# A change to a kernel

A Trainium2 kernel in Tile. Each change is traced through the code before it is run; then its result is given, and at the end why.

## The inputs

From the reference program:

~~~python
kernel_name = 'mk_xattn_ffn_d2_seqx_r8_9b742b'
~~~

The reference program's inputs, by name, type and shape:

~~~text
x: float32 [128, 64, 128]
ctx_1024: float32 [128, 64, 128]
mask_SxS2_ik0: int32 [64, 64]
mask_Bx1x1xS2_if1: int32 [128, 1, 1, 64]
L0_xattn_Wq: float32 [128, 128]
L0_xattn_bq: float32 [128]
L0_xattn_Wk: float32 [128, 128]
L0_xattn_bk: float32 [128]
L0_xattn_Wv: float32 [128, 128]
L0_xattn_bv: float32 [128]
L0_xattn_Wo: float32 [128, 128]
L0_xattn_bo: float32 [128]
L0_ffn_Wr: float32 [8, 128]
L0_ffn_Wqkv: float32 [8, 128, 384]
L0_ffn_Wo: float32 [8, 128, 128]
L1_xattn_sa_wq: float32 [128, 128]
L1_xattn_sa_bq: float32 [128]
L1_xattn_sa_wk: float32 [128, 128]
L1_xattn_sa_bk: float32 [128]
L1_xattn_sa_wv: float32 [128, 128]
L1_xattn_sa_bv: float32 [128]
L1_xattn_sa_wo: float32 [128, 128]
L1_xattn_sa_bo: float32 [128]
L1_xattn_ca_wq: float32 [128, 128]
L1_xattn_ca_bq: float32 [128]
L1_xattn_ca_wk: float32 [128, 128]
L1_xattn_ca_bk: float32 [128]
L1_xattn_ca_wv: float32 [128, 128]
L1_xattn_ca_bv: float32 [128]
L1_xattn_ca_wo: float32 [128, 128]
L1_xattn_ca_bo: float32 [128]
L1_xattn_ff_w1: float32 [128, 512]
L1_xattn_ff_b1: float32 [512]
L1_xattn_ff_w2: float32 [512, 128]
L1_xattn_ff_b2: float32 [128]
L1_xattn_g1: float32 [128]
L1_xattn_b1: float32 [128]
L1_xattn_g2: float32 [128]
L1_xattn_b2: float32 [128]
L1_xattn_g3: float32 [128]
L1_xattn_b3: float32 [128]
L1_ffn_router_w: float32 [16, 128]
L1_ffn_bias: float32 [16]
L1_ffn_gate_w: float32 [16, 128, 128]
L1_ffn_up_w: float32 [16, 128, 128]
L1_ffn_down_w: float32 [16, 128, 128]
L1_ffn_sh_gate_w: float32 [128, 256]
L1_ffn_sh_up_w: float32 [128, 256]
L1_ffn_sh_down_w: float32 [256, 128]
~~~

## The kernel

This version passes the check below. Parts that the changes do not touch are left out, as marked.

~~~python
import math
from contextlib import ExitStack, contextmanager
import numpy as np
import concourse.bass as bass
import concourse.tile as tile
from concourse import mybir
from concourse.masks import make_identity
from concourse._compat import with_exitstack
F32 = mybir.dt.float32
I32 = mybir.dt.int32
AF = mybir.ActivationFunctionType
ALU = mybir.AluOpType
AX = mybir.AxisListType
PSUM = bass.MemoryType.PSUM
DRAM = bass.MemoryType.DRAM
P = 128
S = 64
NB = 8
CH = NB * S
T = CH // P
NH = 16
HD = P // NH
NP = NH // 2
NR = 4
E0 = 8
KT = 8
ROT = 64
E1 = 16
NG, TKG, TOPK = 4, 2, 4
EPG = E1 // NG
NEG = -1.0e30
HUGE = 3.0e38
VECS = [
    "L0_xattn_bq", "L0_xattn_bk", "L0_xattn_bv",
# ... lines 35 to 38 left out
ROWS = [
    "L0_xattn_bo", "L1_xattn_sa_bo", "L1_xattn_ca_bo", "L1_xattn_ff_b2",
    "L1_xattn_g1", "L1_xattn_b1", "L1_xattn_g2", "L1_xattn_b2", "L1_xattn_g3", "L1_xattn_b3",
]
MATS = [
    "L0_xattn_Wq", "L0_xattn_Wk", "L0_xattn_Wv", "L0_xattn_Wo",
    "L1_xattn_sa_wq", "L1_xattn_sa_wk", "L1_xattn_sa_wv", "L1_xattn_sa_wo",
    "L1_xattn_ca_wq", "L1_xattn_ca_wk", "L1_xattn_ca_wv", "L1_xattn_ca_wo",
]
C_M4, C_BM, C_RK, C_COS, C_SIN, C_TRI, C_END = 0, 4, 132, 134, 198, 262, 518
def rearranged(a, pattern, **sizes):
    sides = []
    for side in pattern.split("->"):
        groups, inside = [], False
        for w in side.replace("(", " ( ").replace(")", " ) ").split():
            if w in "()":
                inside = w == "("
                groups += [[]] if inside else []
            elif inside:
                groups[-1].append(w)
            else:
                groups.append([w])
        sides.append(groups)
    left, right = sides
    for g, n in zip(left, a.shape):
        known = math.prod(sizes[w] for w in g if w in sizes)
        sizes.update({w: n // known for w in g if w not in sizes})
    names = [w for g in left for w in g]
    a = a.reshape([sizes[w] for w in names]).transpose([names.index(w) for g in right for w in g])
    return a.reshape([math.prod(sizes[w] for w in g) for g in right])
class Banks:
    def __init__(self, pool, slots):
        self.tile, self.slots = pool.tile, slots
class Buf:
    def __init__(self, pool, shape, name, tag, slots, dtype, real=None, turn=None):
        self.name, self.turn, self.line = name, turn, False
        self.pool, self.shape, self.tag, self.slots, self.dtype, self.real = pool, shape, tag, slots, dtype, real
        self.writers, self.readers, self.left, self.free_at, self.slot = [], [], 0, 0.0, None
class View:
    def __init__(self, buf, shadow, steps=()):
        self.buf, self.shadow, self.steps = buf, shadow, steps
    def __getitem__(self, k):
        return View(self.buf, self.shadow[k], self.steps + (("__getitem__", (k,), {}),))
    def rearrange(self, pattern, **kw):
        return View(self.buf, rearranged(self.shadow, pattern, **kw), self.steps + (("rearrange", (pattern,), kw),))
    def unsqueeze(self, i):
        return View(self.buf, np.expand_dims(self.shadow, i), self.steps + (("unsqueeze", (i,), {}),))
    def to_broadcast(self, shape):
        return View(self.buf, np.broadcast_to(self.shadow, shape), self.steps + (("to_broadcast", (shape,), {}),))
    def place(self):
        v = self.buf.real
        for name, args, kw in self.steps:
            v = getattr(v, name)(*args, **kw)
        return v
def elements(v):
    shape = v.shadow.shape if isinstance(v, View) else v.shape
    return math.prod(shape[1:])
def large(v):
    if isinstance(v, View):
        return not isinstance(v.buf.pool, Banks) and elements(v) > 1
    return hasattr(v, "shape") and elements(v) > 1
class Op:
    def __init__(self, n, engine, chunk):
        self.n, self.engine, self.chunk = n, engine, chunk
        self.calls, self.us, self.late, self.mode = [], 0.0, 0.1, None
        self.deps, self.then, self.waits, self.ready, self.start, self.end = set(), [], 0, 0.0, 0.0, 0.0
        self.bufs, self.news, self.line_up, self.done = [], [], [], False
class Plan:
    def __init__(self, tc, window, prompt=(), pace=0):
        self.prompt, self.pace = prompt, pace
        self.tc, self.nc, self.window = tc, tc.nc, window
        self.ops, self.chunk, self.group = [], 0, None
        self.tags, self.turns = {}, {}
        nc = tc.nc
        self.V, self.A, self.G, self.T, self.Y = (
            Recorder(self, e, n) for e, n in ((nc.vector, "V"), (nc.scalar, "A"), (nc.gpsimd, "G"), (nc.tensor, "T"), (nc.sync, "Y"))
        )
    def new(self, pool, shape, name, slots=None, dtype=F32, tag=None, in_turn=False):
        tag = name if tag is None else tag
        slots = pool.slots[tag] if isinstance(pool, Banks) else slots
        turn = None
        if in_turn:
            turn = self.turns.setdefault(tag, [0, 0])
            turn[0] += 1
            turn = (turn, turn[0])
        return View(Buf(pool, shape, name, tag, slots, dtype, turn=turn), np.broadcast_to(np.int8(0), shape))
    def held(self, tile):
        return View(Buf(None, list(tile.shape), None, None, 0, None, tile), np.broadcast_to(np.int8(0), list(tile.shape)))
    @contextmanager
    def one(self, us=None, line_up=()):
        self.group = []
        yield
        calls, self.group = self.group, None
        op = self._add(calls, us)
        op.line_up = [v.buf for v in line_up]
        for b in op.line_up:
            b.line = True
    def record(self, engine, eng, method, args, kw):
        call = (engine, eng, method, args, kw)
        if self.group is not None:
            self.group.append(call)
        else:
            self._add([call], None)
# ... lines 142 to 148 left out
        for engine, _, method, args, kw in calls:
# ... lines 150 to 180 left out
    def free_slots(self, b):
        return self.tags.setdefault((id(b.pool), b.tag), [0.0] * b.slots)
    def leaves(self, op, b):
        return all(
            all(d.done or b in d.bufs for d in x.deps) and all(min(self.free_slots(n)) < math.inf for n in x.news)
            for x in op.then if b in x.bufs
        )
    def run(self):
# ... lines 189 to 265 left out
        for op in order:
            for b in op.news:
                b.real = b.pool.tile(b.shape, b.dtype, name=b.name, tag=f"{b.tag}.{b.slot}", bufs=1)
# ... lines 269 to 274 left out
class Recorder:
    def __init__(self, plan, eng, name):
        self.plan, self.eng, self.name = plan, eng, name
    def __getattr__(self, method):
        return lambda *args, **kw: self.plan.record(self.name, self.eng, method, args, kw)
def duration(engine, method, out, args, kw):
    n = elements(out)
    if engine == "T":
# ... lines 283 to 286 left out
        one = max(0.00084 * n, 0.00087 * max(m, 64))
# ... lines 288 to 291 left out
    ins = [v for v in (*args[1:], *kw.values()) if hasattr(v, "shape") or isinstance(v, View)]
    n = max([n, *map(elements, ins)])
    if engine == "A":
        scaled = hasattr(kw.get("scale"), "shape") or isinstance(kw.get("scale"), View)
        return (0.35 if scaled else 0.06) + n * 0.00083, 0.2, None
    if engine == "V":
        return 0.06 + n / 960 + (0.12 if method == "tensor_scalar" and len(ins) == 3 and n > P else 0.0), 0.15, None
    if kw.get("op") == ALU.pow or ALU.pow in args:
        return 1.0, 0.1, None
    whole = [v for v in ins if isinstance(v, View) and not any(k[0] == "to_broadcast" for k in v.steps)]
    return 0.1 + n * (0.0023 if len(whole) > 1 and min(map(elements, whole)) == n else 0.0019), 0.1, None
@with_exitstack
def two_layers(ctx: ExitStack, tc: tile.TileContext, a: dict, out: bass.AP):
    nc = tc.nc
    n_seq = a["x"].shape[0]
    NCH = n_seq // NB
    const = ctx.enter_context(tc.tile_pool(name="const", bufs=1))
    kept = ctx.enter_context(tc.tile_pool(name="kept", bufs=1, space=DRAM))
    ident = const.tile([P, P], F32, name="ident")
    make_identity(nc, ident)
    cst = const.tile([P, C_END], F32, name="cst")
    nc.sync.dma_start(out=cst, in_=a["consts"])
    vec = const.tile([P, len(VECS) + 4], F32, name="vec")
    nc.sync.dma_start(out=vec, in_=a["vecs"])
    col = {n: vec[:, i : i + 1] for i, n in enumerate(VECS)}
    ff_b1 = [vec[:, len(VECS) + i : len(VECS) + i + 1] for i in range(4)]
    mats = const.tile([P, len(MATS), P], F32, name="mats")
    nc.scalar.dma_start(out=mats, in_=a["mats"].rearrange("m i o -> i m o"))
    mat = {n: mats[:, i, :] for i, n in enumerate(MATS)}
    rows_t = const.tile([P, len(ROWS), P], F32, name="rows_t")
    nc.scalar.dma_start(out=rows_t, in_=a["rows"].unsqueeze(0).to_broadcast([P, len(ROWS), P]))
    row = {n: rows_t[:, i, :] for i, n in enumerate(ROWS)}
    over_t = lambda r: r.unsqueeze(1).to_broadcast([P, T, P])
    ones = const.tile([P, S], F32, name="ones")
    nc.vector.memset(ones, 1.0)
    powers = const.tile([P, 4], F32, name="powers")
    for i, v in enumerate((-0.5, 0.5, 1.0e-5, -1.0)):
        nc.vector.memset(powers[:, i : i + 1], v)
    x_mid = [kept.tile([P, T, P], F32, name=f"xm{c}", tag=f"xm{c}") for c in range(NCH)]
    c_mid = [kept.tile([P, CH], F32, name=f"cm{c}", tag=f"cm{c}") for c in range(NCH)]
    def normed(pl, src, sb, affine=False, role="", n=3):
        V, A, G = pl.V, pl.A, pl.G
        st = pl.new(sb, [P, T, 6], "ln_st", 2, tag="ln_st" + role)
        mv = pl.new(sb, [P, T, 2], "ln_mv", 2, tag="ln_mv" + role)
        for t in range(T):
            V.bn_stats(st[:, t], src[:, t])
        for t in range(T):
            V.bn_aggr(mv[:, t], st[:, t])
        rs = pl.new(sb, [P, T], "ln_rs", 2, tag="ln_rs" + role)
        same = lambda i: powers[:, i : i + 1].to_broadcast([P, T])
        if affine:
            G.tensor_tensor(rs, mv[:, :, 1], same(1), ALU.pow)
            G.tensor_tensor(rs, rs, same(2), ALU.add)
            V.reciprocal(rs, rs)
        else:
            G.tensor_tensor(rs, mv[:, :, 1], same(2), ALU.add)
            G.tensor_tensor(rs, rs, same(0), ALU.pow)
        off = pl.new(sb, [P, T], "ln_off", 2, tag="ln_off" + role)
        G.tensor_tensor(off, mv[:, :, 0], rs, ALU.mult)
        G.tensor_tensor(off, off, same(3), ALU.mult)
        z = pl.new(sb, [P, T, P], "z", n, tag="z" + role)
        for t in range(T):
            A.activation(z[:, t], src[:, t], AF.Identity, bias=off[:, t : t + 1], scale=rs[:, t : t + 1])
        return z
    def turned(pl, src, sb, ps, tag, gamma=None, beta=None, dst=None, role="", n=2):
        p = pl.new(ps, [P, CH], "tr_ps", tag=tag)
        with pl.one():
            for t in range(T):
                pl.T.transpose(p[:, t * P : (t + 1) * P], src[:, t], ident)
        if dst is None:
            dst = pl.new(sb, [P, CH], "zT", n, tag="zT" + role)
        if gamma is None:
            pl.A.copy(dst, p)
        else:
            pl.V.tensor_scalar(dst, p, gamma, beta, ALU.mult, ALU.add)
        return dst
    V1 = HD + 1
    class Attention:
        def __init__(self, pl, pool, ps, n_v, n_kx, s, t, o="o"):
            one = pool("at1")
            self.pl, self.sb, self.ps, self.n_kx, self.s, self.t, self.o = pl, pool("at2"), ps, n_kx, s, t, o
            v_bd = [one.tile([P, NB, NP, 2 * V1], F32, name=f"v_bd{i}", tag=f"v_bd{i}") for i in range(n_v)]
# ... lines 374 to 379 left out
            for w in ("L0_xattn_", "L1_xattn_sa_", "L1_xattn_ca_"):
                self.bk[w] = one.tile([P, NR], F32, name=f"bk{len(self.bk)}", tag=f"bk{len(self.bk)}")
                nc.vector.tensor_scalar(self.bk[w], cst[:, C_M4 : C_M4 + NR], col[w + "bk"], None, ALU.mult)
            self.n = 0
        def run(self, c, zT, kvT, w, resid, dst, mask=None, role=""):
# ... lines 385 to 388 left out
            V, A, G, T_ = pl.V, pl.A, pl.G, pl.T
# ... lines 390 to 475 left out
    def biases(m, raw):
        nc.vector.tensor_copy(m, raw)
        nc.vector.tensor_scalar(m, m, 0.0, NEG, ALU.is_equal, ALU.mult)
    def query_key_mask(pool, src):
        raw = pool.tile([P, S], I32, name="qk_raw")
        for j in range(2):
            nc.sync.dma_start(out=raw[j * S : (j + 1) * S], in_=src)
        m = pool.tile([P, S], F32, name="qk_m")
        biases(m, raw)
        return lambda t: m.unsqueeze(1).unsqueeze(1).to_broadcast([P, 2, NR, S])
    def key_mask(pl, sb, c, src):
        raw = pl.new(sb, [P, T, S], "k_raw", 1, dtype=I32)
        two = src[c * NB : (c + 1) * NB].rearrange("(t j) k -> j t k", j=2)
        for j in range(2):
            pl.Y.dma_start(out=raw[j * S : (j + 1) * S], in_=two[j].unsqueeze(0).to_broadcast([S, T, S]))
        m = pl.new(sb, [P, T, S], "k_m", 2, in_turn=True)
        pl.V.tensor_copy(m, raw)
        pl.V.tensor_scalar(m, m, 0.0, NEG, ALU.is_equal, ALU.mult)
        return lambda t: m[:, t : t + 2].unsqueeze(2).to_broadcast([P, 2, NR, S])
    def routed_attention(x):
        NS = 2 * NB
        with ExitStack() as st:
            pool = lambda name, bufs=1, **kw: st.enter_context(tc.tile_pool(name=name, bufs=bufs, **kw))
            one, sb = pool("ra1"), pool("ra2")
            ps = banks(pool, a=4, b=4)
            pl = Plan(tc, 3)
            V, A, G, T_ = pl.V, pl.A, pl.G, pl.T
            wqkv = one.tile([P, E0, 3 * P], F32, name="wqkv")
            nc.sync.dma_start(out=wqkv, in_=a["L0_ffn_Wqkv"].rearrange("e i j -> i e j"))
            wo = one.tile([P, E0, P], F32, name="ra_wo")
            nc.scalar.dma_start(out=wo, in_=a["L0_ffn_Wo"].rearrange("e j i -> j e i"))
            wr = one.tile([P, 2 * P - E0], F32, name="wr")
            nc.vector.memset(wr, 0.0)
            nc.sync.dma_start(out=wr[:, P - E0 : P], in_=a["L0_ffn_WrT"])
            spread = one.tile([P, P, KT], F32, name="spread")
            nc.vector.tensor_copy(spread, ident.unsqueeze(2).to_broadcast([P, P, KT]))
            def route(g):
                z = [normed(pl, xs[2 * g + i], sb) for i in range(2)]
                zT = [turned(pl, t, sb, ps, "b") for t in z]
                psl = pl.new(ps, [P, S], "psl", tag="b")
                with pl.one():
                    for j in range(NS):
                        T_.matmul(
                            psl, lhsT=wr[:, P - E0 - E0 * j : 2 * P - E0 - E0 * j],
                            rhs=zT[j // NB][:, (j % NB) * S : (j % NB + 1) * S], start=j == 0, stop=j == NS - 1,
                        )
                rows = pl.new(sb, [P, 2, S], "rows", 2)
                sig = rows[:, 1, :]
                A.activation(sig, psl, AF.Sigmoid)
                top = pl.new(sb, [P, KT], "top", 1)
                V.max(out=top, in_=sig)
                left = pl.new(sb, [P, S], "left", 1)
                V.match_replace(out=left, in_to_replace=top, in_values=sig, imm_value=-1.0)
                taken = pl.new(sb, [P, S], "taken", 1)
                V.tensor_scalar(taken, left, 0.0, None, ALU.is_lt)
                cum = pl.new(sb, [P, S], "cum", 1)
                V.tensor_tensor_scan(cum, ones[:, :S], taken, 0.0, ALU.mult, ALU.add)
                V.tensor_tensor(rows[:, 0, :], cum, taken, ALU.mult)
                return z, rows
            def slots(t):
                return t.rearrange("p (e b r) -> p b e r", e=E0, b=NB)
            def natural(t):
                return t.rearrange("p (b e r) -> p b e r", e=E0, b=NB)
            xs = [pl.held(t) for t in x]
            na = lambda shape, name: pl.new(ps, shape, name, tag="a")
            nb = lambda shape, name: pl.new(ps, shape, name, tag="b")
            ns = lambda shape, name, n=2: pl.new(sb, shape, name, n)
            for c in range(NCH):
                pl.chunk = c
                if c % 2 == 0:
                    zs, rows = route(c // 2)
                z = zs[c % 2]
                psr = na([P, 4, 2, S], "psr")
                with pl.one():
                    for t in range(4):
                        at = (c % 2) * S + 16 * t
                        T_.matmul(
                            psr[:, t].rearrange("p u s -> p (u s)"),
                            lhsT=spread[:, at : at + 16, :].rearrange("p a r -> p (a r)"),
                            rhs=rows.rearrange("p u s -> p (u s)"), start=True, stop=True,
                        )
                hot = ns([P, 4, 2, S], "hot")
                for b2 in range(2):
                    V.tensor_scalar(
                        hot[:, :, b2, :], psr[:, :, 0, :], cst[:, C_RK + b2 : C_RK + b2 + 1], None, ALU.is_equal
                    )
                gated = ns([P, 4, 2, S], "gated")
                for b2 in range(2):
                    V.tensor_tensor(gated[:, :, b2, :], hot[:, :, b2, :], psr[:, :, 1, :], ALU.mult)
                psh = na([P, 4, P], "psh")
                with pl.one():
                    for t in range(4):
                        T_.transpose(psh[:, t], hot[:, t].rearrange("p u s -> p (u s)"), ident)
                hotT = ns([P, 4, P], "hotT")
                A.copy(hotT, psh)
                psg = na([P, CH], "psg")
                with pl.one():
                    for t in range(4):
                        T_.matmul(psg[:, t * P : (t + 1) * P], lhsT=z[:, t], rhs=hotT[:, t], start=True, stop=True)
                xg = ns([P, CH], "xg")
                V.tensor_copy(slots(xg), natural(psg))
                trig = []
                for name, at in (("cosg", C_COS), ("sing", C_SIN)):
                    pc = na([ROT, CH], f"ps_{name}")
                    T_.matmul(pc, lhsT=cst[:, at : at + ROT], rhs=hotT.rearrange("p t s -> p (t s)"), start=True, stop=True)
                    t = ns([ROT, CH], name)
                    V.tensor_copy(slots(t), natural(pc))
                    trig.append(t)
                rot = []
                for u in range(3):
                    p3 = na([P, CH], f"ps3{u}")
                    with pl.one():
                        for e in range(E0):
                            T_.matmul(
                                p3[:, e * S : (e + 1) * S], lhsT=wqkv[:, e, u * P : (u + 1) * P],
                                rhs=xg[:, e * S : (e + 1) * S], start=True, stop=True,
                            )
                    r = ns([P, CH], f"rot{u}")
                    if u == 2:
                        A.copy(r, p3)
                    else:
                        sw = ns([ROT, CH], f"sw{u}")
                        A.copy(sw[0 : ROT // 2], p3[ROT // 2 : ROT])
                        A.copy(sw[ROT // 2 : ROT], p3[0 : ROT // 2])
                        A.copy(r[ROT:P], p3[ROT:P])
                        V.tensor_tensor(r[0:ROT], trig[0], p3[0:ROT], ALU.mult)
                        G.tensor_tensor(sw, sw, trig[1], ALU.mult)
                        V.tensor_tensor(r[0:ROT], r[0:ROT], sw, ALU.add)
                    rot.append(r)
                pss, psv = nb([P, 4, P], "ra_pss"), nb([P, 4, P], "ra_psv")
                with pl.one():
                    for t in range(4):
                        cut = slice(t * P, (t + 1) * P)
                        T_.matmul(pss[:, t], lhsT=rot[0][:, cut], rhs=rot[1][:, cut], start=True, stop=True)
                with pl.one():
                    for t in range(4):
                        T_.transpose(psv[:, t], rot[2][:, t * P : (t + 1) * P], ident)
                v = ns([P, 4, P], "ra_v")
                A.copy(v, psv)
                sc = ns([P, 4, P], "sc")
                V.scalar_tensor_tensor(
                    sc, pss, 1.0 / math.sqrt(P), cst[:, C_BM : C_BM + P].unsqueeze(1).to_broadcast([P, 4, P]), ALU.mult, ALU.add
                )
                mx = ns([P, 4], "ra_mx")
                V.tensor_reduce(mx, sc, AX.X, ALU.max)
                G.tensor_tensor(sc, sc, mx.unsqueeze(2).to_broadcast([P, 4, P]), ALU.subtract)
                A.activation(sc, sc, AF.Exp)
                su = ns([P, 4], "ra_su")
                V.tensor_reduce(su, sc, AX.X, ALU.add)
                V.reciprocal(su, su)
                G.tensor_tensor(sc, sc, su.unsqueeze(2).to_broadcast([P, 4, P]), ALU.mult)
# ... lines 627 to 642 left out
                xp = ns([P, CH], "xp")
                V.tensor_copy(natural(xp), slots(psp))
                psy = nb([P, 4, P], "psy")
                with pl.one():
                    for t in range(4):
                        T_.transpose(psy[:, t], xp[:, t * P : (t + 1) * P], ident)
                y = ns([P, 4, P], "y")
                A.copy(y, psy)
                psz = nb([P, T, P], "psz")
                with pl.one():
                    for t in range(4):
                        T_.matmul(
                            psz[:, t], lhsT=gated[:, t].rearrange("p u s -> p (u s)"), rhs=y[:, t], start=True, stop=True
                        )
                V.tensor_tensor(xs[c], xs[c], psz, ALU.add)
                pl.Y.dma_start(out=pl.held(x_mid[c]), in_=xs[c])
            pl.run()
    def second_layer():
        with ExitStack() as st:
            pool = lambda name, bufs=1, **kw: st.enter_context(tc.tile_pool(name=name, bufs=bufs, **kw))
            one, sb, dram = pool("la1"), pool("la2"), pool("la_d", space=DRAM)
            ps = banks(pool, a=4, m=3, y=1)
            pl = Plan(tc, 5, prompt="m", pace=25)
            decoder = decoder_block(pl, pool, one, sb, ps)
            experts = expert_layer(pl, one, sb, dram, ps)
            for c in range(NCH):
                pl.chunk = c
                x = pl.new(sb, [P, T, P], "x", 5)
                pl.Y.dma_start(out=x, in_=pl.held(x_mid[c]))
                cT = pl.new(sb, [P, CH], "cT", 3)
                pl.Y.dma_start(out=cT, in_=pl.held(c_mid[c]))
                decoder(c, x, cT)
                experts(c, x)
            pl.run()
    def decoder_block(pl, pool, one, sb, ps):
        w1 = one.tile([P, 4, P], F32, name="w1")
        nc.sync.dma_start(out=w1, in_=a["L1_xattn_ff_w1"].rearrange("i (f o) -> i f o", f=4))
        w2 = one.tile([P, 4, P], F32, name="w2")
        nc.scalar.dma_start(out=w2, in_=a["L1_xattn_ff_w2"].rearrange("(f i) o -> i f o", f=4))
        shift = one.tile([P, 2, P], F32, name="shift")
        nc.vector.tensor_tensor(shift[:, 0], row["L1_xattn_b1"], row["L1_xattn_ca_bo"], ALU.add)
        nc.vector.tensor_tensor(shift[:, 1], row["L1_xattn_b2"], row["L1_xattn_ff_b2"], ALU.add)
        qk = query_key_mask(one, a["mask_SxS2_ik0"])
        attend = Attention(pl, pool, ps, 2, 1, ("a",) * NR, "m", "a")
        def moved(zn, gamma, shift, role):
            r = pl.new(sb, [P, T, P], "r", 1, tag="r" + role)
            pl.G.tensor_tensor(r, zn, over_t(gamma), ALU.mult)
            pl.G.tensor_tensor(r, r, over_t(shift), ALU.add)
            return r
        def run(c, x, cT):
            z = normed(pl, x, sb, role="0", n=1)
            zT = turned(pl, z, sb, ps, "m", role="0", n=1)
            r = pl.new(sb, [P, T, P], "r", 2, tag="r0")
            pl.G.tensor_tensor(r, z, over_t(row["L1_xattn_sa_bo"]), ALU.add)
            attend.run(c, zT, zT, "L1_xattn_sa_", r, r, qk, "0")
            z = normed(pl, r, sb, affine=True, role="1", n=1)
            zT = turned(pl, z, sb, ps, "m", col["L1_xattn_g1"], col["L1_xattn_b1"], role="1", n=1)
            r = moved(z, row["L1_xattn_g1"], shift[:, 0], "1")
            km = key_mask(pl, sb, c, a["mask_Bx1x1xS2_if1"])
            attend.run(c, zT, cT, "L1_xattn_ca_", r, r, km, "1")
            z = normed(pl, r, sb, affine=True, role="2", n=1)
            zT = turned(pl, z, sb, ps, "m", col["L1_xattn_g2"], col["L1_xattn_b2"], role="2", n=1)
            r = moved(z, row["L1_xattn_g2"], shift[:, 1], "2")
            h = []
            for f in range(4):
                ph = pl.new(ps, [P, CH], "ph", tag="m")
                pl.T.matmul(ph, lhsT=w1[:, f], rhs=zT, start=True, stop=True)
                h.append(pl.new(sb, [P, CH], "h", 1, tag=f"h{f}"))
                pl.A.activation(h[f], ph, AF.Relu, bias=ff_b1[f])
            po = pl.new(ps, [P, T, P], "po", tag="m")
            with pl.one():
                for t in range(T):
                    for f in range(4):
                        pl.T.matmul(po[:, t], lhsT=h[f][:, t * P : (t + 1) * P], rhs=w2[:, f], start=f == 0, stop=f == 3)
            pl.V.tensor_tensor(r, r, po, ALU.add)
            r = moved(normed(pl, r, sb, affine=True, role="3", n=1), row["L1_xattn_g3"], row["L1_xattn_b3"], "3")
            pl.G.tensor_tensor(x, x, r, ALU.add)
        return run
    def expert_layer(pl, one, sb, dram, ps):
        wg = one.tile([P, E1 + 2, P], F32, name="wg")
        wu = one.tile([P, E1 + 2, P], F32, name="wu")
        wd = one.tile([P, E1 + 2, P], F32, name="wd")
# ... lines 725 to 730 left out
        rw = one.tile([P, E1], F32, name="rw")
        nc.sync.dma_start(out=rw, in_=a["L1_ffn_router_wT"])
        bias = one.tile([P, E1], F32, name="r_bias")
        nc.sync.dma_start(out=bias, in_=a["L1_ffn_bias"].unsqueeze(0).to_broadcast([P, E1]))
        tri = cst[:, C_TRI : C_TRI + E1 * E1].rearrange("p (i j) -> p i j", i=E1)
        V, A, G, T_ = pl.V, pl.A, pl.G, pl.T
        def rank(v, n, name):
            dims = [P, T, n, n]
            other, own = v.unsqueeze(2).to_broadcast(dims), v.unsqueeze(3).to_broadcast(dims)
            gt = pl.new(sb, dims, f"{name}_gt", 2)
            eq = pl.new(sb, dims, f"{name}_eq", 2)
            V.tensor_tensor(gt, other, own, ALU.is_gt)
            V.tensor_tensor(eq, other, own, ALU.is_equal)
            G.tensor_tensor(eq, eq, tri[:, :n, :n].unsqueeze(1).to_broadcast(dims), ALU.mult)
            V.tensor_tensor(gt, gt, eq, ALU.add)
            r = pl.new(sb, [P, T, n], f"{name}_r", 2)
            V.tensor_reduce(r, gt, AX.X, ALU.add)
            return r
        def route(z):
            psl = pl.new(ps, [P, T, E1], "r_psl", tag="m")
            with pl.one():
# ... lines 752 to 811 left out
        def run(c, x):
            zT = turned(pl, normed(pl, x, sb, role="4", n=1), sb, ps, "m", role="4")
            all_w = route(zT)
            py = pl.new(ps, [P, CH], "y")
            for e in range(E1 + 2):
                ph = pl.new(ps, [P, CH], "gate", tag="m")
                T_.matmul(ph, lhsT=wg[:, e], rhs=zT, start=True, stop=True)
                pu = pl.new(ps, [P, CH], "up", tag="m")
                T_.matmul(pu, lhsT=wu[:, e], rhs=zT, start=True, stop=True)
                g = pl.new(sb, [P, CH], "mo_g", 3, in_turn=True)
                A.activation(g, ph, AF.Silu)
                if e < E1:
                    G.tensor_tensor(g, g, all_w[e], ALU.mult)
                act = pl.new(sb, [P, CH], "mo_a", 3, in_turn=True)
                V.tensor_tensor(act, g, pu, ALU.mult)
                T_.matmul(py, lhsT=wd[:, e], rhs=act, start=e == 0, stop=e == E1 + 1)
            yT = pl.new(sb, [P, CH], "yT", 1)
            A.copy(yT, py)
            pt = pl.new(ps, [P, T, P], "pt", tag="m")
            with pl.one():
                for t in range(T):
                    T_.transpose(pt[:, t], yT[:, t * P : (t + 1) * P], ident)
            V.tensor_tensor(x, x, pt, ALU.add)
            pl.Y.dma_start(out=pl.held(tokens(out, c)), in_=x)
        return run
    def banks(pool, **slots):
        ps = pool("banks", space=PSUM)
        return Banks(ps, slots)
    def tokens(t, c):
        return t[c * NB : (c + 1) * NB].rearrange("(t u) s d -> (u s) t d", u=2)
    def cross_attention(x):
        with ExitStack() as st:
            pool = lambda name, bufs=1, **kw: st.enter_context(tc.tile_pool(name=name, bufs=bufs, **kw))
            sb = pool("xa2")
            ps = banks(pool, s0=1, s1=1, s2=1, s3=1, t=2, o=1, m=1)
            pl = Plan(tc, 4, prompt="m", pace=6)
            attend = Attention(pl, pool, ps, 3, 3, ("s0", "s1", "s2", "s3"), "t")
            xs = [pl.held(t) for t in x]
            for c in range(NCH):
                pl.chunk = c
                pl.Y.dma_start(out=xs[c], in_=tokens(a["x"], c))
                t = pl.new(sb, [P, T, P], "ld", 3)
                pl.Y.dma_start(out=t, in_=tokens(a["ctx_1024"], c))
                cT = pl.new(sb, [P, CH], "cT", 4)
                turned(pl, t, None, ps, "m", dst=cT)
                pl.Y.dma_start(out=pl.held(c_mid[c]), in_=cT)
                zT = turned(pl, normed(pl, xs[c], sb), sb, ps, "m")
                pl.G.tensor_tensor(xs[c], xs[c], over_t(row["L0_xattn_bo"]), ALU.add)
                attend.run(c, zT, cT, "L0_xattn_", xs[c], xs[c])
            pl.run()
    with tc.tile_pool(name="stream", bufs=1) as stream:
        x = [stream.tile([P, T, P], F32, name=f"x{c}", tag=f"x{c}") for c in range(NCH)]
        cross_attention(x)
        routed_attention(x)
    second_layer()
def _constants():
    import numpy as np
    c = np.zeros((P, C_END), np.float32)
    p = np.arange(P)
    c[p, C_M4 + p // HD % NR] = 1.0
    same = p[:, None] // KT == p[None, :] // KT
    c[:, C_BM : C_BM + P] = np.where(same & (p[:, None] >= p[None, :]), 0.0, -1.0e30)
    for b2 in range(2):
        c[:, C_RK + b2] = np.where(p // S == b2, p % KT + 1, -1)
    half = ROT // 2
    inv = (1.0 / np.float32(10000.0) ** (np.arange(half, dtype=np.float32) * np.float32(2.0) / np.float32(ROT))).astype(np.float32)
    ang = (p % S).astype(np.float32)[:, None] * inv[None, :]
    c[:, C_COS : C_COS + ROT] = np.tile(np.cos(ang), 2)
    c[:, C_SIN : C_SIN + ROT] = np.concatenate([-np.sin(ang), np.sin(ang)], 1)
    i = np.arange(E1)
    c[:, C_TRI:] = (i[None, :] < i[:, None]).astype(np.float32).reshape(-1)
    return c
def kernel(**inputs):
    import numpy as np
    import concourse.bacc as bacc
    from concourse.bass_utils import run_bass_kernel_spmd
    g = {n: np.asarray(v) for n, v in inputs.items()}
    n_seq = g["x"].shape[0]
    arrays = {
        "consts": _constants(),
        "vecs": np.stack([g[n] for n in VECS] + list(g["L1_xattn_ff_b1"].reshape(4, P)), 1),
        "rows": np.stack([g[n] for n in ROWS]),
        "mats": np.stack([g[n].T if n.startswith("L0") else g[n] for n in MATS]),
        "L0_ffn_WrT": g["L0_ffn_Wr"].T,
        "L1_ffn_router_wT": g["L1_ffn_router_w"].T,
        "mask_Bx1x1xS2_if1": g["mask_Bx1x1xS2_if1"].reshape(n_seq, S),
    }
    for n in (
        "x", "ctx_1024", "mask_SxS2_ik0", "L0_ffn_Wqkv", "L0_ffn_Wo", "L1_xattn_ff_w1", "L1_xattn_ff_w2",
        "L1_ffn_bias", "L1_ffn_gate_w", "L1_ffn_up_w", "L1_ffn_down_w", "L1_ffn_sh_gate_w", "L1_ffn_sh_up_w", "L1_ffn_sh_down_w",
    ):
        arrays[n] = g[n]
    arrays = {f"in_{n}": np.ascontiguousarray(v) for n, v in arrays.items()}
    nc = bacc.Bacc("TRN2", target_bir_lowering=False, num_devices=1)
    aps = {
        n[3:]: nc.dram_tensor(n, v.shape, mybir.dt.from_np(v.dtype), kind="ExternalInput").ap() for n, v in arrays.items()
    }
    out = nc.dram_tensor("out_0", (n_seq, S, P), F32, kind="ExternalOutput").ap()
    with tile.TileContext(nc) as tc:
        two_layers(tc, aps, out)
    r = run_bass_kernel_spmd(nc, [arrays], core_ids=[0])
    return r.results[0]["out_0"]
~~~

## The check

Each version is built for the chip and then run in the instruction-level simulator with its race detector on. The run must end, and the outputs must be finite and agree with the reference within bounds. A version can fail by a data race, a semaphore race, a deadlock, NaN or inf, wrong values, a read of memory that it has not written, or a refusal by the build. The simulator fills memory that was never written with NaN and refuses most reads of bytes that still belong to an earlier tile. Tile gives a tile its slot at its first write; tiles of one tag take their slots in the order in which the code first writes them, while other ready work may be reordered; a deadlock over slots is found when the kernel is built.

## Change 1, to the kernel above

~~~diff
--- before.py
+++ after.py
@@ -28,6 +28,7 @@
 E1 = 16
 NG, TKG, TOPK = 4, 2, 4
 EPG = E1 // NG
+PACE1 = 25
 NEG = -1.0e30
 HUGE = 3.0e38
 VECS = [
@@ -45,7 +46,7 @@
     "L1_xattn_sa_wq", "L1_xattn_sa_wk", "L1_xattn_sa_wv", "L1_xattn_sa_wo",
     "L1_xattn_ca_wq", "L1_xattn_ca_wk", "L1_xattn_ca_wv", "L1_xattn_ca_wo",
 ]
-C_M4, C_BM, C_RK, C_COS, C_SIN, C_TRI, C_END = 0, 4, 132, 134, 198, 262, 518
+C_M4, C_BM, C_RK, C_COS, C_SIN, C_TRI, C_R8, C_END = 0, 4, 132, 134, 198, 262, 518, 526
 def rearranged(a, pattern, **sizes):
     sides = []
     for side in pattern.split("->"):
@@ -303,8 +304,7 @@
 @with_exitstack
 def two_layers(ctx: ExitStack, tc: tile.TileContext, a: dict, out: bass.AP):
     nc = tc.nc
-    n_seq = a["x"].shape[0]
-    NCH = n_seq // NB
+    NCH = a["x"].shape[0]
     const = ctx.enter_context(tc.tile_pool(name="const", bufs=1))
     kept = ctx.enter_context(tc.tile_pool(name="kept", bufs=1, space=DRAM))
     ident = const.tile([P, P], F32, name="ident")
@@ -328,7 +328,6 @@
     for i, v in enumerate((-0.5, 0.5, 1.0e-5, -1.0)):
         nc.vector.memset(powers[:, i : i + 1], v)
     x_mid = [kept.tile([P, T, P], F32, name=f"xm{c}", tag=f"xm{c}") for c in range(NCH)]
-    c_mid = [kept.tile([P, CH], F32, name=f"cm{c}", tag=f"cm{c}") for c in range(NCH)]
     def normed(pl, src, sb, affine=False, role="", n=3):
         V, A, G = pl.V, pl.A, pl.G
         st = pl.new(sb, [P, T, 6], "ln_st", 2, tag="ln_st" + role)
@@ -492,68 +491,85 @@
         pl.V.tensor_copy(m, raw)
         pl.V.tensor_scalar(m, m, 0.0, NEG, ALU.is_equal, ALU.mult)
         return lambda t: m[:, t : t + 2].unsqueeze(2).to_broadcast([P, 2, NR, S])
-    def routed_attention(x):
-        NS = 2 * NB
+    def first_layer():
         with ExitStack() as st:
             pool = lambda name, bufs=1, **kw: st.enter_context(tc.tile_pool(name=name, bufs=bufs, **kw))
-            one, sb = pool("ra1"), pool("ra2")
-            ps = banks(pool, a=4, b=4)
-            pl = Plan(tc, 3)
-            V, A, G, T_ = pl.V, pl.A, pl.G, pl.T
-            wqkv = one.tile([P, E0, 3 * P], F32, name="wqkv")
-            nc.sync.dma_start(out=wqkv, in_=a["L0_ffn_Wqkv"].rearrange("e i j -> i e j"))
-            wo = one.tile([P, E0, P], F32, name="ra_wo")
-            nc.scalar.dma_start(out=wo, in_=a["L0_ffn_Wo"].rearrange("e j i -> j e i"))
-            wr = one.tile([P, 2 * P - E0], F32, name="wr")
-            nc.vector.memset(wr, 0.0)
-            nc.sync.dma_start(out=wr[:, P - E0 : P], in_=a["L0_ffn_WrT"])
-            spread = one.tile([P, P, KT], F32, name="spread")
-            nc.vector.tensor_copy(spread, ident.unsqueeze(2).to_broadcast([P, P, KT]))
-            def route(g):
-                z = [normed(pl, xs[2 * g + i], sb) for i in range(2)]
-                zT = [turned(pl, t, sb, ps, "b") for t in z]
-                psl = pl.new(ps, [P, S], "psl", tag="b")
-                with pl.one():
-                    for j in range(NS):
-                        T_.matmul(
-                            psl, lhsT=wr[:, P - E0 - E0 * j : 2 * P - E0 - E0 * j],
-                            rhs=zT[j // NB][:, (j % NB) * S : (j % NB + 1) * S], start=j == 0, stop=j == NS - 1,
-                        )
-                rows = pl.new(sb, [P, 2, S], "rows", 2)
-                sig = rows[:, 1, :]
-                A.activation(sig, psl, AF.Sigmoid)
-                top = pl.new(sb, [P, KT], "top", 1)
-                V.max(out=top, in_=sig)
-                left = pl.new(sb, [P, S], "left", 1)
-                V.match_replace(out=left, in_to_replace=top, in_values=sig, imm_value=-1.0)
-                taken = pl.new(sb, [P, S], "taken", 1)
-                V.tensor_scalar(taken, left, 0.0, None, ALU.is_lt)
-                cum = pl.new(sb, [P, S], "cum", 1)
-                V.tensor_tensor_scan(cum, ones[:, :S], taken, 0.0, ALU.mult, ALU.add)
-                V.tensor_tensor(rows[:, 0, :], cum, taken, ALU.mult)
-                return z, rows
-            def slots(t):
-                return t.rearrange("p (e b r) -> p b e r", e=E0, b=NB)
-            def natural(t):
-                return t.rearrange("p (b e r) -> p b e r", e=E0, b=NB)
-            xs = [pl.held(t) for t in x]
-            na = lambda shape, name: pl.new(ps, shape, name, tag="a")
-            nb = lambda shape, name: pl.new(ps, shape, name, tag="b")
-            ns = lambda shape, name, n=2: pl.new(sb, shape, name, n)
+            one, sb = pool("fl1"), pool("fl2")
+            ps = banks(pool, a=4, m=4)
+            pl = Plan(tc, 4, prompt="m", pace=PACE1)
+            attend = Attention(pl, pool, ps, 2, 2, ("a",) * NR, "m", "a")
+            routed = routed_attention(pl, one, sb, ps, pool("fl_d", space=DRAM))
+            xs = []
             for c in range(NCH):
                 pl.chunk = c
-                if c % 2 == 0:
-                    zs, rows = route(c // 2)
-                z = zs[c % 2]
-                psr = na([P, 4, 2, S], "psr")
-                with pl.one():
-                    for t in range(4):
-                        at = (c % 2) * S + 16 * t
-                        T_.matmul(
-                            psr[:, t].rearrange("p u s -> p (u s)"),
-                            lhsT=spread[:, at : at + 16, :].rearrange("p a r -> p (a r)"),
-                            rhs=rows.rearrange("p u s -> p (u s)"), start=True, stop=True,
-                        )
+                xs.append(pl.new(sb, [P, T, P], "x", 6))
+                pl.Y.dma_start(out=xs[c], in_=a["x"][c])
+                cT = pl.new(sb, [P, CH], "cT", 3)
+                pl.Y.dma_start(out=cT, in_=a["ctxT"][c])
+                zT = turned(pl, normed(pl, xs[c], sb, n=2), sb, ps, "m")
+                pl.G.tensor_tensor(xs[c], xs[c], over_t(row["L0_xattn_bo"]), ALU.add)
+                attend.run(c, zT, cT, "L0_xattn_", xs[c], xs[c])
+                if c % 2:
+                    routed(c - 1, xs[c - 1 :])
+            pl.run()
+    def routed_attention(pl, one, sb, ps, dram):
+        NS = 2 * NB
+        V, A, G, T_ = pl.V, pl.A, pl.G, pl.T
+        wqkv = one.tile([P, E0, 3 * P], F32, name="wqkv")
+        nc.sync.dma_start(out=wqkv, in_=a["L0_ffn_Wqkv"].rearrange("e i j -> i e j"))
+        wo = one.tile([P, E0, P], F32, name="ra_wo")
+        nc.scalar.dma_start(out=wo, in_=a["L0_ffn_Wo"].rearrange("e j i -> j e i"))
+        wr = one.tile([P, 2 * P - E0], F32, name="wr")
+        nc.vector.memset(wr, 0.0)
+        nc.sync.dma_start(out=wr[:, P - E0 : P], in_=a["L0_ffn_WrT"])
+        hotTs = [one.tile([P, 4, 2, E0, KT], F32, name=f"hotT{i}") for i in range(2)]
+        for t in hotTs:
+            nc.gpsimd.memset(t, 0.0)
+        hotTs = [pl.held(t) for t in hotTs]
+        def route(xs):
+            z = [normed(pl, x, sb, role="r", n=3) for x in xs]
+            zT = [turned(pl, t, sb, ps, "m", role="r") for t in z]
+            psl = pl.new(ps, [P, S], "psl", tag="m")
+            with pl.one():
+                for j in range(NS):
+                    T_.matmul(
+                        psl, lhsT=wr[:, P - E0 - E0 * j : 2 * P - E0 - E0 * j],
+                        rhs=zT[j // NB][:, (j % NB) * S : (j % NB + 1) * S], start=j == 0, stop=j == NS - 1,
+                    )
+            rows = pl.new(sb, [P, 2, S], "rows", 2)
+            sig = rows[:, 1, :]
+            A.activation(sig, psl, AF.Sigmoid)
+            top = pl.new(sb, [P, KT], "top", 1)
+            V.max(out=top, in_=sig)
+            left = pl.new(sb, [P, S], "left", 1)
+            V.match_replace(out=left, in_to_replace=top, in_values=sig, imm_value=-1.0)
+            taken = pl.new(sb, [P, S], "taken", 1)
+            V.tensor_scalar(taken, left, 0.0, None, ALU.is_lt)
+            cum = pl.new(sb, [P, S], "cum", 1)
+            V.tensor_tensor_scan(cum, ones[:, :S], taken, 0.0, ALU.mult, ALU.add)
+            V.tensor_tensor(rows[:, 0, :], cum, taken, ALU.mult)
+            flat = pl.new(dram, [P, 2 * S], "rows_d", 2)
+            pl.Y.dma_start(out=flat, in_=rows.rearrange("p u s -> p (u s)"))
+            psT = pl.new(ps, [S, P], "rankT_ps", tag="m")
+            T_.transpose(psT, rows[:, 0, :], ident)
+            rankT = pl.new(sb, [P, NB, E0], "rankT", 2)
+            for b2 in range(2):
+                A.copy(rankT[b2 * S : (b2 + 1) * S], psT.rearrange("s (t u e) -> u s t e", u=2, e=E0)[b2])
+            return z, flat, rankT
+        def slots(t):
+            return t.rearrange("p (e b r) -> p b e r", e=E0, b=NB)
+        def natural(t):
+            return t.rearrange("p (b e r) -> p b e r", e=E0, b=NB)
+        na = lambda shape, name: pl.new(ps, shape, name, tag="m")
+        nb = lambda shape, name: pl.new(ps, shape, name, tag="m")
+        ns = lambda shape, name, n=2: pl.new(sb, shape, name, n)
+        def run(c, xs):
+            zs, flat, rankT = route(xs)
+            for i, (x, z) in enumerate(zip(xs, zs)):
+                psr = ns([P, 4, 2, S], "psr")
+                of = flat[i * S : (i + 1) * S].rearrange("(t a) (u s) -> a t u s", t=4, u=2)
+                for r in range(KT):
+                    pl.Y.dma_start(out=psr[r:P:KT], in_=of)
                 hot = ns([P, 4, 2, S], "hot")
                 for b2 in range(2):
                     V.tensor_scalar(
@@ -562,27 +578,26 @@
                 gated = ns([P, 4, 2, S], "gated")
                 for b2 in range(2):
                     V.tensor_tensor(gated[:, :, b2, :], hot[:, :, b2, :], psr[:, :, 1, :], ALU.mult)
-                psh = na([P, 4, P], "psh")
-                with pl.one():
-                    for t in range(4):
-                        T_.transpose(psh[:, t], hot[:, t].rearrange("p u s -> p (u s)"), ident)
-                hotT = ns([P, 4, P], "hotT")
-                A.copy(hotT, psh)
+                hotT = hotTs[i]
+                for b2 in range(2):
+                    half = slice(b2 * S, (b2 + 1) * S)
+                    dims = [S, 4, E0, KT]
+                    V.tensor_tensor(
+                        hotT[half, :, b2], rankT[half, 4 * i : 4 * i + 4].unsqueeze(3).to_broadcast(dims),
+                        cst[half, C_R8 : C_R8 + KT].unsqueeze(1).unsqueeze(1).to_broadcast(dims), ALU.is_equal,
+                    )
                 psg = na([P, CH], "psg")
                 with pl.one():
                     for t in range(4):
-                        T_.matmul(psg[:, t * P : (t + 1) * P], lhsT=z[:, t], rhs=hotT[:, t], start=True, stop=True)
+                        T_.matmul(psg[:, t * P : (t + 1) * P], lhsT=z[:, t], rhs=hotT[:, t].rearrange("p u e r -> p (u e r)"), start=True, stop=True)
                 xg = ns([P, CH], "xg")
                 V.tensor_copy(slots(xg), natural(psg))
-                trig = []
-                for name, at in (("cosg", C_COS), ("sing", C_SIN)):
-                    pc = na([ROT, CH], f"ps_{name}")
-                    T_.matmul(pc, lhsT=cst[:, at : at + ROT], rhs=hotT.rearrange("p t s -> p (t s)"), start=True, stop=True)
-                    t = ns([ROT, CH], name)
-                    V.tensor_copy(slots(t), natural(pc))
-                    trig.append(t)
+                pc = na([P, CH], "ps_trig")
+                T_.matmul(pc, lhsT=cst[:, C_COS : C_COS + 2 * ROT], rhs=hotT.rearrange("p t u e r -> p (t u e r)"), start=True, stop=True)
+                trig = ns([P, CH], "trig")
+                V.tensor_copy(slots(trig), natural(pc))
                 rot = []
-                for u in range(3):
+                for u in range(2):
                     p3 = na([P, CH], f"ps3{u}")
                     with pl.one():
                         for e in range(E0):
@@ -591,16 +606,13 @@
                                 rhs=xg[:, e * S : (e + 1) * S], start=True, stop=True,
                             )
                     r = ns([P, CH], f"rot{u}")
-                    if u == 2:
-                        A.copy(r, p3)
-                    else:
-                        sw = ns([ROT, CH], f"sw{u}")
-                        A.copy(sw[0 : ROT // 2], p3[ROT // 2 : ROT])
-                        A.copy(sw[ROT // 2 : ROT], p3[0 : ROT // 2])
-                        A.copy(r[ROT:P], p3[ROT:P])
-                        V.tensor_tensor(r[0:ROT], trig[0], p3[0:ROT], ALU.mult)
-                        G.tensor_tensor(sw, sw, trig[1], ALU.mult)
-                        V.tensor_tensor(r[0:ROT], r[0:ROT], sw, ALU.add)
+                    sw = ns([P, CH], f"sw{u}")
+                    A.copy(sw[ROT : ROT + ROT // 2], p3[ROT // 2 : ROT])
+                    A.copy(sw[ROT + ROT // 2 : 2 * ROT], p3[0 : ROT // 2])
+                    A.copy(r[ROT:P], p3[ROT:P])
+                    V.tensor_tensor(r[0:ROT], trig[0:ROT], p3[0:ROT], ALU.mult)
+                    G.tensor_tensor(sw[0:ROT], sw[ROT:P], trig[ROT:P], ALU.mult)
+                    V.tensor_tensor(r[0:ROT], r[0:ROT], sw[0:ROT], ALU.add)
                     rot.append(r)
                 pss, psv = nb([P, 4, P], "ra_pss"), nb([P, 4, P], "ra_psv")
                 with pl.one():
@@ -608,8 +620,11 @@
                         cut = slice(t * P, (t + 1) * P)
                         T_.matmul(pss[:, t], lhsT=rot[0][:, cut], rhs=rot[1][:, cut], start=True, stop=True)
                 with pl.one():
-                    for t in range(4):
-                        T_.transpose(psv[:, t], rot[2][:, t * P : (t + 1) * P], ident)
+                    for e in range(E0):
+                        T_.matmul(
+                            psv[e % 2 * S : (e % 2 + 1) * S, e // 2], lhsT=xg[:, e * S : (e + 1) * S],
+                            rhs=wqkv[:, e, 2 * P :], start=True, stop=True,
+                        )
                 v = ns([P, 4, P], "ra_v")
                 A.copy(v, psv)
                 sc = ns([P, 4, P], "sc")
@@ -654,9 +669,9 @@
                         T_.matmul(
                             psz[:, t], lhsT=gated[:, t].rearrange("p u s -> p (u s)"), rhs=y[:, t], start=True, stop=True
                         )
-                V.tensor_tensor(xs[c], xs[c], psz, ALU.add)
-                pl.Y.dma_start(out=pl.held(x_mid[c]), in_=xs[c])
-            pl.run()
+                V.tensor_tensor(x, x, psz, ALU.add)
+                pl.Y.dma_start(out=pl.held(x_mid[c]), in_=x)
+        return run
     def second_layer():
         with ExitStack() as st:
             pool = lambda name, bufs=1, **kw: st.enter_context(tc.tile_pool(name=name, bufs=bufs, **kw))
@@ -670,7 +685,7 @@
                 x = pl.new(sb, [P, T, P], "x", 5)
                 pl.Y.dma_start(out=x, in_=pl.held(x_mid[c]))
                 cT = pl.new(sb, [P, CH], "cT", 3)
-                pl.Y.dma_start(out=cT, in_=pl.held(c_mid[c]))
+                pl.Y.dma_start(out=cT, in_=a["ctxT"][c])
                 decoder(c, x, cT)
                 experts(c, x)
             pl.run()
@@ -832,37 +847,12 @@
                 for t in range(T):
                     T_.transpose(pt[:, t], yT[:, t * P : (t + 1) * P], ident)
             V.tensor_tensor(x, x, pt, ALU.add)
-            pl.Y.dma_start(out=pl.held(tokens(out, c)), in_=x)
+            pl.Y.dma_start(out=pl.held(out[c]), in_=x)
         return run
     def banks(pool, **slots):
         ps = pool("banks", space=PSUM)
         return Banks(ps, slots)
-    def tokens(t, c):
-        return t[c * NB : (c + 1) * NB].rearrange("(t u) s d -> (u s) t d", u=2)
-    def cross_attention(x):
-        with ExitStack() as st:
-            pool = lambda name, bufs=1, **kw: st.enter_context(tc.tile_pool(name=name, bufs=bufs, **kw))
-            sb = pool("xa2")
-            ps = banks(pool, s0=1, s1=1, s2=1, s3=1, t=2, o=1, m=1)
-            pl = Plan(tc, 4, prompt="m", pace=6)
-            attend = Attention(pl, pool, ps, 3, 3, ("s0", "s1", "s2", "s3"), "t")
-            xs = [pl.held(t) for t in x]
-            for c in range(NCH):
-                pl.chunk = c
-                pl.Y.dma_start(out=xs[c], in_=tokens(a["x"], c))
-                t = pl.new(sb, [P, T, P], "ld", 3)
-                pl.Y.dma_start(out=t, in_=tokens(a["ctx_1024"], c))
-                cT = pl.new(sb, [P, CH], "cT", 4)
-                turned(pl, t, None, ps, "m", dst=cT)
-                pl.Y.dma_start(out=pl.held(c_mid[c]), in_=cT)
-                zT = turned(pl, normed(pl, xs[c], sb), sb, ps, "m")
-                pl.G.tensor_tensor(xs[c], xs[c], over_t(row["L0_xattn_bo"]), ALU.add)
-                attend.run(c, zT, cT, "L0_xattn_", xs[c], xs[c])
-            pl.run()
-    with tc.tile_pool(name="stream", bufs=1) as stream:
-        x = [stream.tile([P, T, P], F32, name=f"x{c}", tag=f"x{c}") for c in range(NCH)]
-        cross_attention(x)
-        routed_attention(x)
+    first_layer()
     second_layer()
 def _constants():
     import numpy as np
@@ -879,7 +869,8 @@
     c[:, C_COS : C_COS + ROT] = np.tile(np.cos(ang), 2)
     c[:, C_SIN : C_SIN + ROT] = np.concatenate([-np.sin(ang), np.sin(ang)], 1)
     i = np.arange(E1)
-    c[:, C_TRI:] = (i[None, :] < i[:, None]).astype(np.float32).reshape(-1)
+    c[:, C_R8:] = np.arange(1, KT + 1)
+    c[:, C_TRI:C_R8] = (i[None, :] < i[:, None]).astype(np.float32).reshape(-1)
     return c
 def kernel(**inputs):
     import numpy as np
@@ -887,6 +878,8 @@
     from concourse.bass_utils import run_bass_kernel_spmd
     g = {n: np.asarray(v) for n, v in inputs.items()}
     n_seq = g["x"].shape[0]
+    def in_tiles(t):
+        return t.reshape(n_seq // NB, T, P, P).transpose(0, 2, 1, 3)
     arrays = {
         "consts": _constants(),
         "vecs": np.stack([g[n] for n in VECS] + list(g["L1_xattn_ff_b1"].reshape(4, P)), 1),
@@ -894,10 +887,12 @@
         "mats": np.stack([g[n].T if n.startswith("L0") else g[n] for n in MATS]),
         "L0_ffn_WrT": g["L0_ffn_Wr"].T,
         "L1_ffn_router_wT": g["L1_ffn_router_w"].T,
+        "x": in_tiles(g["x"]),
+        "ctxT": g["ctx_1024"].reshape(n_seq // NB, CH, P).transpose(0, 2, 1),
         "mask_Bx1x1xS2_if1": g["mask_Bx1x1xS2_if1"].reshape(n_seq, S),
     }
     for n in (
-        "x", "ctx_1024", "mask_SxS2_ik0", "L0_ffn_Wqkv", "L0_ffn_Wo", "L1_xattn_ff_w1", "L1_xattn_ff_w2",
+        "mask_SxS2_ik0", "L0_ffn_Wqkv", "L0_ffn_Wo", "L1_xattn_ff_w1", "L1_xattn_ff_w2",
         "L1_ffn_bias", "L1_ffn_gate_w", "L1_ffn_up_w", "L1_ffn_down_w", "L1_ffn_sh_gate_w", "L1_ffn_sh_up_w", "L1_ffn_sh_down_w",
     ):
         arrays[n] = g[n]
@@ -906,8 +901,8 @@
     aps = {
         n[3:]: nc.dram_tensor(n, v.shape, mybir.dt.from_np(v.dtype), kind="ExternalInput").ap() for n, v in arrays.items()
     }
-    out = nc.dram_tensor("out_0", (n_seq, S, P), F32, kind="ExternalOutput").ap()
+    out = nc.dram_tensor("out_0", (n_seq // NB, P, T, P), F32, kind="ExternalOutput").ap()
     with tile.TileContext(nc) as tc:
         two_layers(tc, aps, out)
     r = run_bass_kernel_spmd(nc, [arrays], core_ids=[0])
-    return r.results[0]["out_0"]
+    return r.results[0]["out_0"].transpose(0, 2, 1, 3).reshape(n_seq, S, P)
~~~

### Trace

1. The hunks, in order:
   - `PACE1` is added. `cst` grows by 8 columns (`C_R8`=518, `C_END`=526).
   - `NCH` becomes `a["x"].shape[0]`. `c_mid` goes away.
   - `first_layer` replaces `cross_attention` and the old loop: banks a=4, m=4; tags `x` (6), `cT` (3).
   - `routed_attention` becomes a builder. `hotTs` are two fixed tiles. `route` adds `rows_d` in DRAM, `psT` and `rankT`.
   - `run(c, xs)`: `psr` moves to SBUF by DMA, `hotT` is made by comparison, `trig` is one tile, `sw` is 128 partitions, V is multiplied directly into `psv`, and the result is stored to `x_mid[c]`.
   - `second_layer` loads `a["ctxT"][c]`. The output is stored as `out[c]`.
   - Host: `in_tiles`, `ctxT`, the new `out` shape, and an inverse transpose.

2. Do the host layouts agree with the old `tokens` view? The old view sends sequence 2t+u, position s to partition u*64+s, block t. `in_tiles` reshapes a chunk to `[T, P, P]`, so token t*128+p goes to `[p, t]`, with p = u*64+s. These are equal. `ctxT` gives `[d, t*128+p]`, which is what the removed `turned(..., dst=cT)` produced. The return `transpose(0, 2, 1, 3)` undoes the output layout. `NCH` now reads the chunk axis of size n_seq/8, so its value is unchanged.

3. The constants: `C_TRI:C_R8` spans 518-262 = 256 = 16*16. `c[:, C_R8:]` receives 1..8 in eight columns. Reads of `tri` stop at `C_TRI + 256`. No overlap.

4. PSUM: a=4 plus m=4 is eight banks of 2 KiB. `psT` is 128 fp32 per partition on 64 partitions, and `ps_trig` is 512 fp32; each fits one bank.

5. `rankT`: `rows[:, 0, :]` is `[128, 64]`, its rows being j*8+e over 16 sequences, so the transpose output is `[64, 128]`. `"s (t u e) -> u s t e"` gives t=8, and index b2 takes `[64, 8, 8]`, written to partitions b2*64 onward. Both halves are written before use. For i=0 the comparison reads blocks 0..3, for i=1 blocks 4..7, which are sequences 2t+u of each chunk. The view drops its leading `u` dim before use, leaving s as the partition dim.

6. `hotT`: does the unwritten off-diagonal part hold NaN? `nc.gpsimd.memset(t, 0.0)` fills each tile once, and later writes touch only `hotT[half, :, b2]`, the same positions each pair. The off-diagonal stays 0. Row (u,s), column (u,e,r) is 1 where rank equals r+1, the same matrix as the old transposed `hot`. Reuse across pairs goes through two long-lived `held` bufs. The two tiles carry distinct names and no explicit tag; whether the tag follows the name is not settled by the printed lines, so no finding is taken from it.

7. `psr`: `flat[i*S:(i+1)*S]` is `[64, 128]`, and `"(t a) (u s) -> a t u s"` is `[16, 4, 2, 64]`. `psr[r:P:KT]` is 16 partitions r, r+8, ..., r+120. The eight DMAs r=0..7 cover all 128, and partition a*8+r gets row t*16+a, as the removed `spread` matmul did. The partition step lies in dim 0. The source `rows_d` is written by one DMA from the completed `rows`.

8. `trig` and `sw`: `cst[:, C_COS : C_COS + 2*ROT]` is columns 134..261, cosine then sine, so `pc` rows 0..63 are cos and 64..127 sin. `A.copy` fills `sw[64:96]` from `p3[32:64]` and `sw[96:128]` from `p3[0:32]`; GpSimd then reads `sw[64:128]` and `trig[64:128]`, both starting at 64 and both in SBUF, writing `sw[0:64]`. Every element is written before it is read. Output partitions differ from input partitions there; the Trainium skill's GPSIMD page says each core works on its native 16 partitions for `tensor_tensor`, so this is a doubt about silicon. How the check treats it is not shown, and it stays open.

9. `psv`: e=0 writes partitions 0..63 of block 0, e=1 partitions 64..127 of block 0, e=7 partitions 64..127 of block 3. Does a later `start=True` destroy earlier blocks? The Trainium skill's PSUM page says the flag clears bits over the bank's quadrants, not data, and each product here is complete in one matmul. Data stays. The layout matches the old transpose of `rot[2]`.

10. Who calls `run`, and with which index? `if c % 2: routed(c - 1, xs[c - 1 :])`. First call at c=1: the argument is 0 and `xs[0:]` holds chunks 0 and 1. At c=3: the argument is 2 with chunks 2 and 3. At the last trip, c=NCH-1: the argument is NCH-2 with the last two chunks.

11. Inside, `for i, (x, z) in enumerate(zip(xs, zs)):` moves only i, x and z. The end of the body is `pl.Y.dma_start(out=pl.held(x_mid[c]), in_=x)`, where `c` is the parameter. Does anything advance it? The old loop header with `pl.chunk = c` is replaced and no new line assigns `c`. The left-out middle lines are unchanged from a body whose `c` was the outer loop variable, with no reason there to rebind it. So for the first call, i=0 stores chunk 0 into `x_mid[0]` and i=1 stores chunk 1 into `x_mid[0]` as well. The second call stores both chunks into `x_mid[2]`.

12. Who writes `x_mid[1]`, `x_mid[3]`, ...? The removed line stored `xs[c]` for every c, and nothing replaces it for odd c. Yet `second_layer` runs c over `range(NCH)` with `pl.Y.dma_start(out=x, in_=pl.held(x_mid[c]))`. At c=1 that reads a DRAM tile with its own tag `xm1` and no writer anywhere. NCH is at least 2, because the passing `route` already took `xs[2*g+1]`. The read occurs on every schedule.

13. Remaining places: `x` has 6 slots for pairs under window 4 and `zr` has 3; the slot choice sits in the left-out part of `run`, so no cycle is claimed. The two stores into `x_mid[0]` hit one tile, which Tile orders.

14. Ranking: the read of never-written `x_mid[1]` is certain. Its NaN fill, or wrong values in the even chunks (overwritten by the odd ones), would be consequences behind it. The GpSimd partition shift and the untagged `hotT` tiles are only possible faults. The forecast is a read of an unwritten DRAM tile when the second layer loads chunk 1.

Verdict before the run: it reads memory that it has not written, or goes out of bounds (chance of passing: 4 in 100).

### Result

The version produced NaN or inf.

~~~text
NonfiniteError: xm1_81 has 65536 nan elements, 100%
~~~

## Trying a fix

Steps 11 and 12 found this fault: `xm1_81` is `x_mid[1]`, and 65536 = 128*4*128 is its whole size, hence 100%. The store has to name each chunk of the pair; `c + i` at that store supplies it and leaves the builder's interface alone.

~~~diff
--- before.py
+++ after.py
@@ -671,5 +671,5 @@
                         )
                 V.tensor_tensor(x, x, psz, ALU.add)
-                pl.Y.dma_start(out=pl.held(x_mid[c]), in_=x)
+                pl.Y.dma_start(out=pl.held(x_mid[c + i]), in_=x)
         return run
     def second_layer():
~~~

With c = 0, 2, ... and i = 0, 1, the stores fill every `x_mid` tile once, so each load of the second layer finds its own chunk. The patch adds no tile and no transfer. The risk is a second fault hidden behind the NaN: a wrong layout in `rankT`, `psr` or `trig`, or a left-out line that rebinds `i`. The layouts recount correctly, so a pass is likely. Chance of passing: 87 in 100.

The patched version passed the check.

The patched version passed, so storing to `x_mid[c + i]` cures the fault, and it was not run on a chip. It gives up nothing of the change; the load of each odd chunk now has a store to wait for, which it needs. The same cure could stand at the call, by handing `run` the destination tiles. The pass also shows that no second fault that the check can see lay behind the NaN.

## Why change 1 failed

The rule comes from the check's text and the code: in the simulator, memory that no instruction wrote holds NaN, so every tile whose values the kernel uses must first be stored. Before the change the store stood in the loop over all chunks, so `c` was the chunk itself. A chip would be harmed too (not run): odd chunks would load whatever the memory held, and each even tile would take two different chunks in turn.

The trace in hindsight. Steps 10 to 12 decided it, and they hold. The outcome came as NaN, which step 14 named as a consequence of the unwritten read. Step 11 rested partly on left-out lines, for "no reason there to rebind it"; the patched version agrees with it.

Step 8's doubt closes by a settled fact: Pool cores are counted from the operand's start partition, so reading from 64 and writing from 0 keeps each lane on one core. The patched version has those lines and the untagged `hotT` tiles of step 6, so the check accepts both. Step 13's slot question also ends with no deadlock in the patched version.

To carry over. When a loop body becomes a function called once for a group of items, check every index in it that used the old loop variable, stores at the end above all, and list which destination tile each trip writes against which tiles are later loaded.
